# A change to a kernel

A Trainium2 kernel in Tile for eight cores. Each change is traced through the code before it is run; then its result is given, and at the end why.

## The inputs

From the reference program:

~~~python
kernel_name = 'mk_adj_resnorm_d2_adj_r2_2e3fe5'
~~~

The reference program's inputs, by name, type and shape, before any split over the cores:

~~~text
x: bfloat16 [5120, 64]
adj: bfloat16 [5120, 5120]
L0_gnn_W_u: bfloat16 [64, 64]
L0_gnn_diag_u: bfloat16 [2048]
L0_gnn_par_u: bfloat16 [2]
L0_gnn_W_i: bfloat16 [64, 64]
L0_gnn_diag_i: bfloat16 [3072]
L0_gnn_par_i: bfloat16 [2]
L0_gnn_ln_gamma: bfloat16 [64]
L0_gnn_ln_beta: bfloat16 [64]
L1_gnn_weights: bfloat16 [4, 64, 64]
L1_gnn_bias: bfloat16 [64]
~~~

## The kernel

This version passes the check below.

~~~python
import concourse.bass as bass
from concourse import mybir
from concourse.masks import make_identity
BF = mybir.dt.bfloat16
F32 = mybir.dt.float32
ALU = mybir.AluOpType
AX = mybir.AxisListType
ACTF = mybir.ActivationFunctionType
GROUPS = [list(range(8))]
EPS = 1e-5
def input_shard_spec():
    ax = ("core_a", "core_b", "hbm")
    return {"adj": (None, ax), "x": (ax, None)}
class Chains:
    def __init__(self, fill=None):
        self.tasks = []
        self.fill = fill
    def add(self, eng, ns, fn, *deps, prio=0):
        ns = ns if isinstance(ns, tuple) else (ns,)
        engs = (eng,) if len(ns) == 1 else tuple(eng)
        self.tasks.append((dict(zip(engs, ns)), fn, deps, prio))
        return len(self.tasks) - 1
    def emit(self):
        free, done, ran, left = {}, {}, {}, list(range(len(self.tasks)))
        def hop(d, eng):
            if ran[d] == eng:
                return {"P": 0, "A": 34}.get(eng, 127)
            return 200 if ran[d] == "P" else 140
        while left:
            cand = []
            for i in left:
                engs, fn, deps, _ = self.tasks[i]
                if all(d in done for d in deps):
                    cand.append(min(
                        (max([free.get(e, 0)] + [done[d] + hop(d, e) for d in deps]) + ns, ns, i, e)
                        for e, ns in engs.items()))
            cand = [(end - ns, i, e, ns) for end, ns, i, e in cand]
            t0, i0, e0, _ = min(cand)
            near = 60 if e0 == "P" else 10
            _, i, t, eng, ns = min((self.tasks[i][3], i, t, e, ns)
                                   for t, i, e, ns in cand if t <= t0 + near and e == e0)
            left.remove(i)
            engs, fn, _, _ = self.tasks[i]
            if eng == "P" and self.fill and free.get("P", 0) and t - free["P"] > 150:
                self.fill(int((t - free["P"] - 100) / 40))
            done[i] = free[eng] = t + ns
            ran[i] = eng
            if len(engs) > 1:
                fn(eng)
            else:
                fn()
def kernel(tc, ins, outs):
    nc = tc.nc
    adj, x, out = ins["adj"], ins["x"], outs[0]
    ENG = {getattr(mybir.EngineType, e) for e in ("PE", "DVE", "Activation", "Pool", "SP")}
    def rows_view(ap2d, m):
        return ap2d.rearrange("(r m p) c -> m p r c", p=128, m=5)[m]
    with tc.sbuf_pool(name="sb", bufs=1) as sb, tc.psum_pool(name="ps", bufs=1) as ps, tc.manual_schedule(engines=ENG):
        V, S, T, G = nc.vector, nc.scalar, nc.tensor, nc.gpsimd
        w2 = sb.tile([64, 2, 64], BF, name="w2")
        Ai = [sb.tile([128, 8, 384], BF, name=f"Ai{m}") for m in range(5)]
        Au = [sb.tile([128, 8, 256], BF, name=f"Au{m}") for m in range(5)]
        xo = sb.tile([128, 5, 64], BF, name="xo")
        dg = sb.tile([40, 128], BF, name="dg")
        par = sb.tile([128, 2, 2], BF, name="par")
        def piece(buf, view, m, lo, hi):
            nc.sync.dma_start(out=buf[m][:, lo:hi, :], in_=rows_view(view, m)[:, lo:hi, :])
        pid = V.partition_id()
        eps = sb.tile([128, 1], F32, name="eps")
        V.memset(eps[:], EPS)
        warm = sb.tile([128, 1], F32, name="warm")
        S.activation(out=warm[:], in_=eps[:], func=ACTF.Abs_reciprocal_sqrt)
        G.dma_start(out=w2[:, 0, :], in_=ins["L0_gnn_W_u"][:, :])
        G.dma_start(out=w2[:, 1, :], in_=ins["L0_gnn_W_i"][:, :])
        G.dma_start(out=dg[16:40, :], in_=ins["L0_gnn_diag_i"][:].rearrange("(g p) -> g p", p=128))
        S.dma_start(out=par[:, 0, :], in_=ins["L0_gnn_par_u"][:].partition_broadcast(128))
        S.dma_start(out=par[:, 1, :], in_=ins["L0_gnn_par_i"][:].partition_broadcast(128))
        adj_u, adj_i = adj[:, 0:256], adj[:, 256:640]
        nc.sync.dma_start(out=xo[:].rearrange("p j f -> p (j f)"), in_=x[:, :].rearrange("(p j) f -> p (j f)", j=5))
        piece(Au, adj_u, 0, 0, 4)
        nc.sync.dma_start(out=dg[0:16, :], in_=ins["L0_gnn_diag_u"][:].rearrange("(g p) -> g p", p=128))
        piece(Au, adj_u, 0, 4, 8)
        piece(Au, adj_u, 1, 0, 8)
        piece(Au, adj_u, 2, 0, 8)
        piece(Au, adj_u, 3, 0, 4)
        def items_of(pid):
            return [nc.s_assert_within(v, 0, 1, skip_runtime_bounds_check_because="0 or 1 for every pid in 0..7")
                    for v in (pid >> 2, ((pid + 1) >> 2) - ((pid + 1) >> 3))]
        item = [bass.ds(i, 1) for i in items_of(pid)]
        idb = sb.tile([128, 128], BF, name="idb")
        make_identity(nc, idb[:])
        sel = sb.tile([40, 5], BF, name="sel")
        V.tensor_copy(out=sel[:], in_=idb[0:40, bass.ds(pid * 5, 5)])
        gam = sb.tile([128, 64], BF, name="gam")
        bet = sb.tile([128, 64], BF, name="bet")
        bia = sb.tile([128, 1, 64], BF, name="bia")
        wl = sb.tile([64, 2, 64], BF, name="wl")
        wl2 = sb.tile([128, 2, 64], BF, name="wl2")
        cc1 = sb.tile([128, 2], F32, name="cc1")
        V.memset(cc1[0:64, 0:1], 1.0)
        V.memset(cc1[64:128, 0:1], 2.0)
        V.memset(cc1[0:64, 1:2], 0.0)
        V.memset(cc1[64:128, 1:2], 4.0)
        x1p = sb.tile([128, 5, 128], BF, name="x1p")
        G.memset(x1p[64:128], 0.0)
        def center(E, out_ap, in_ap, n, name, lo=0, hi=128):
            c = sb.tile([128, n], F32, name=f"cs_{name}")[lo:hi, :]
            V.tensor_reduce(out=c, in_=in_ap, op=ALU.add, axis=AX.X)
            E.tensor_scalar_mul(out=c, in0=c, scalar1=-1.0 / 64)
            for j in range(n):
                E.tensor_scalar_add(out=out_ap[:, j, :], in0=in_ap[:, j, :], scalar1=c[:, j:j + 1])
        w2c = sb.tile([64, 2, 2, 64], BF, name="w2c")
        V.tensor_scalar_add(out=w2c[:, :, 1, :], scalar1=-1.0 / 64,
                            in0=idb[0:64, 0:64].rearrange("p (o f) -> p o f", o=1).to_broadcast([64, 2, 64]))
        ws = sb.tile([64, 2], F32, name="ws")
        V.tensor_reduce(out=ws[:], in_=w2[:], op=ALU.add, axis=AX.X)
        V.tensor_scalar_mul(out=ws[:], in0=ws[:], scalar1=-1.0 / 64)
        for j, i in enumerate(item):
            V.tensor_scalar_add(out=w2c[:, j, 0, :], in0=w2[:, i, :].rearrange("p j f -> p (j f)"), scalar1=ws[:, i])
        def dummies(n):
            w = ps.tile([128, 64], F32, name="wrm", tag="tac")
            for _ in range(n):
                T.matmul(w[:], lhsT=idb[:], rhs=idb[:, 0:64], start=True, stop=True)
        ATi = [sb.tile([128, 3, 8, 128], BF, name=f"ATi{m}") for m in range(5)]
        ATu = [sb.tile([128, 2, 8, 128], BF, name=f"ATu{m}") for m in range(5)]
        e_own = [sb.tile([128, n, 64], BF, name=f"e_own{n}") for n in (2, 3)]
        e_all = [sb.tile([128, 8, n, 64], BF, name=f"e_all{n}") for n in (2, 3)]
        ki, ku = [2, 3, 4], [0, 1]
        pairs = (("tp0", "tp1"), ("acc3", "acc4"), ("acc0", "acc1"))
        def Acol(m, d, k):
            return Au[m][:, d, 128 * k:128 * k + 128] if k < 2 else Ai[m][:, d, 128 * (k - 2):128 * (k - 1)]
        def transposes(m, ks, AT, k0, tags, evacs, ds=range(8)):
            n, nd, H = len(ks), len(ds), len(tags)
            R = 128 // H
            pl = [ps.tile([128, n, nd, R], BF, name="pth", tag=t) for t in tags]
            for i, k in enumerate(ks):
                for j, d in enumerate(ds):
                    a = Acol(m, d, k)
                    for h in range(H):
                        s = slice(R * h, R * h + R)
                        T.transpose(pl[h][:, i, j, :], a[s, :], idb[s, s])
            for h in range(H):
                dst = AT[m][:, ks[0] - k0:ks[0] - k0 + n, ds[0]:ds[0] + nd, R * h:R * h + R]
                src = pl[h][:]
                if nd == 8:
                    dst, src = dst.rearrange("p k d c -> p (k d) c"), src.rearrange("p k d c -> p (k d) c")
                if evacs[h] == "v":
                    V.tensor_copy(out=dst, in_=src)
                else:
                    S.copy(out=dst, in_=src)
        def S1(t, m, ks, k0, ds=range(8)):
            for d in ds:
                for k in ks:
                    T.matmul(t[:, k - k0, :], lhsT=Acol(m, d, k), rhs=e_all[m >= 2][:, d, m - 2 * (m >= 2), :],
                             start=(m == 0 and d == 0 and k == ks[0]), stop=(m == 4 and d == 7),
                             skip_group_check=True)
        def AT(k, m, d):
            return ATu[m][:, k, d, :] if k < 2 else ATi[m][:, k - 2, d, :]
        def unit(acc, m, k, b, first, last):
            for d in range(8):
                T.matmul(acc[m][:, d, :], lhsT=AT(k, m, d), rhs=b(k), start=(first and d == 0),
                         stop=last, skip_group_check=True)
        cls = ((0, slice(0, 2)), (1, slice(2, 5)))
        xT = sb.tile([64, 128, 5], BF, name="xT")
        pxt = ps.tile([64, 5, 128], BF, name="pxt", tag="acc3")
        psd = ps.tile([128, 5], F32, name="psd", tag="acc4")
        pe_ = [ps.tile([128, n, 2, 64], F32, name="pe_", tag=t) for n, t in ((2, "acc2"), (3, "acc1"))]
        xc = sb.tile([128, 5, 64], F32, name="xc")
        sc = sb.tile([128, 2], F32, name="sc")
        sd = sb.tile([128, 5], F32, name="sd")
        for j in range(5):
            T.transpose(pxt[:, j, :], xo[:, j, :], idb[:])
        T.matmul(psd[:], lhsT=dg[:], rhs=sel[:], start=True, stop=True)
        S.copy(out=xT[:].rearrange("f p j -> f j p"), in_=pxt[:])
        V.tensor_mul(out=sc[:], in0=par[:, :, 0], in1=par[:, :, 1])
        for j, ms in enumerate((slice(0, 1), slice(1, 5))):
            V.tensor_scalar_mul(out=sd[:, ms], in0=psd[:, ms], scalar1=sc[:, item[j]])
        xTr = xT[:].rearrange("f p j -> f (p j)")
        for j, ms in cls:
            for m in range(ms.start, ms.stop):
                T.matmul(pe_[j][:, m - ms.start, :, :], lhsT=xTr[:, 128 * m:128 * m + 128],
                         rhs=w2c[:, int(m > 0), :, :], start=(m == ms.start), stop=True, skip_group_check=True)
            S.copy(out=xc[:, ms, :], in_=pe_[j][:, :, 1, :])
            for i in range(ms.stop - ms.start):
                m = ms.start + i
                V.scalar_tensor_tensor(out=e_own[j][:, i, :], in0=pe_[j][:, i, 0, :], scalar=sd[:, m:m + 1],
                                       in1=xc[:, m, :], op0=ALU.mult, op1=ALU.add)
            if j == 0:
                V.tensor_copy(out=Au[3][0:1, 4, 0:2], in_=e_own[0][0:1, 1, 0:2])
        def T_users(m):
            transposes(m, ku, ATu, 0, pairs[m % 3], "va")
        T_users(0)
        dummies(12)
        with tc.collective(replica_groups=GROUPS, shared_outs=[e[:] for e in e_all], sems=2) as cc:
            for j in range(2):
                cc.remote_dma_broadcast_einops(e_all[j][:], e_own[j][:], remote_sem=cc.sems[j],
                                               repeat="R p m f -> S p R m f")
            for j in range(2):
                cc.wait_inc(cc.sems[j], 16, acquire=[e_all[j][:]])
        piece(Au, adj_u, 3, 4, 8)
        for m in range(4, 5):
            piece(Au, adj_u, m, 0, 8)
        for m in range(4):
            for h in ((0, 8),) if m < 2 else ((0, 4), (4, 8)):
                piece(Ai, adj_i, m, *h)
        for d in range(0, 8, 2):
            piece(Ai, adj_i, 4, d, d + 2)
        bt = sb.tile([128, 5, 64], BF, name="bt")
        b2 = lambda k: bt[:, k, :]
        tau = ps.tile([128, 2, 64], F32, name="tau", tag="tac")
        T_users(1)
        T_users(2)
        S1(tau, 0, ku, 0)
        S1(tau, 1, ku, 0)
        S1(tau, 2, ku, 0)
        T_users(3)
        S1(tau, 3, ku, 0)
        S1(tau, 4, ku, 0)
        V.tensor_copy(out=bt[:, 0:2, :], in_=tau[:])
        T_users(4)
        xb = sb.tile([128, 5, 64], F32, name="xb")
        betc = sb.tile([128, 1, 64], F32, name="betc")
        wst = [sb.tile([n, 1, 64], F32, name=f"wst{i}") for i, n in enumerate((64, 128, 128))]
        wc0 = sb.tile([128, 1, 64], BF, name="wc0")
        wc1 = sb.tile([128, 1, 64], BF, name="wc1")
        bic = sb.tile([128, 1, 64], BF, name="bic")
        wq = sb.tile([128, 1, 64], BF, name="wq")
        def const_bias():
            center(V, bic[:], bia[:], 1, "bia")
        def const_b0():
            V.memset(wc0[64:128], 0.0)
            V.tensor_sub(out=wst[0][:, 0, :], in0=wl[:, 0, :], in1=wl[:, 1, :])
            V.tensor_add(out=wst[0][:, 0, :], in0=wst[0][:, 0, :], in1=idb[0:64, 0:64])
            center(V, wc0[0:64], wst[0][:], 1, "w0", 0, 64)
        def const_b1():
            lo = slice(0, 64)
            V.tensor_scalar_mul(out=wst[1][:, 0, :], in0=wl2[:, 0, :], scalar1=cc1[:, 0:1])
            V.scalar_tensor_tensor(out=wst[1][lo, 0, :], in0=wl2[lo, 1, :], scalar=-3.0, in1=wst[1][lo, 0, :],
                                   op0=ALU.mult, op1=ALU.add)
            center(V, wc1[:], wst[1][:], 1, "w1")
        def const_b3():
            V.tensor_scalar_mul(out=wst[2][:, 0, :], in0=wl2[:, 1, :], scalar1=cc1[:, 1:2])
            center(V, wq[:], wst[2][:], 1, "wq")
        acc, tac = [], None
        def users_units(m):
            acc.append(ps.tile([128, 8, 64], F32, name=f"acc{m}", tag=f"acc{m}"))
            for k in ku:
                unit(acc, m, k, b2, first=(k == 0), last=False)
        def T_items(m, h, pair):
            transposes(m, ki, ATi, 2, pairs[pair], "va", range(4 * h, 4 * h + 4))
        for m in range(3):
            users_units(m)
        for m in range(4):
            T_items(m, 0, 0)
            T_items(m, 1, 1)
            if tac is None:
                tac = ps.tile([128, 3, 64], F32, name="tac", tag="tac")
            S1(tac, m, ki, 2)
            if m == 0:
                V.memset(gam[0:1, 0:2], 0.0)
                G.dma_start(out=gam[:], in_=ins["L0_gnn_ln_gamma"][:].partition_broadcast(128))
                G.dma_start(out=bet[:], in_=ins["L0_gnn_ln_beta"][:].partition_broadcast(128))
                G.dma_start(out=bia[:, 0, :], in_=ins["L1_gnn_bias"][:].partition_broadcast(128))
                w4 = ins["L1_gnn_weights"]
                G.dma_start(out=wl[:], in_=w4[0:3:2, :, :].rearrange("a i o -> i a o"))
                G.dma_start(out=wl2[0:64, :, :], in_=w4[1:4:2, :, :].rearrange("a i o -> i a o"))
                G.dma_start(out=wl2[64:128, :, :], in_=w4[2:4, :, :].rearrange("a i o -> i a o"))
        for d in range(0, 8, 2):
            S1(tac, 4, ki, 2, range(d, d + 2))
            if d == 2:
                T_items(4, 0, 0)
        V.tensor_copy(out=bt[:, 2:5, :], in_=tac[:])
        T_items(4, 1, 1)
        center(V, betc[:], bet[:].rearrange("p (o f) -> p o f", o=1), 1, "bet")
        for j in range(5):
            V.scalar_tensor_tensor(out=xb[:, j, :], in0=xc[:, j, :], scalar=2.0, in1=betc[:, 0, :],
                                   op0=ALU.mult, op1=ALU.add)
        const_b3()
        X = sb.tile([128, 5, 3, 64], BF, name="X")
        Q = sb.tile([128, 5, 64], BF, name="Q")
        rv = {s: [sb.tile([128, 8, 64], BF, name=f"rv{s}_{m}") for m in range(5)] for s in (2, 3, 4, 5)}
        og = [sb.tile([32, 8, 4, 64], BF, name=f"og{m}") for m in range(5)]
        stat = sb.tile([128, 8, 5], F32, name="stat")
        junk = sb.tile([128, 5, 64], BF, name="junk")
        gh = sb.tile([128, 5, 64], F32, name="gh")
        junk2 = sb.tile([128, 5, 64], F32, name="junk2")
        y2 = sb.tile([128, 5, 64], F32, name="y2")
        zzT = sb.tile([128, 5, 128], BF, name="zzT")
        oo = [sb.tile([128, 64], BF, name=f"oo{m}") for m in range(5)]
        SS, RS, RR, GS, SS2, RS2, RR2, NB = range(8)
        def st(m, i, n=1):
            return stat[:, i, m:m + n]
        ch = Chains()
        bank = dict(enumerate(acc))
        shared = [r[:] for q in rv.values() for r in q] + [o[:] for o in og]
        with tc.collective(replica_groups=GROUPS, shared_outs=shared, sems=25) as cc:
            def sem(s, m):
                return cc.sems[5 * (s - 2) + m]
            def send(s, m, after, both=False):
                P = sb.tile([128, 8, 64], BF, name=f"P{s}_{m}")
                def push():
                    cc.remote_dma_broadcast_einops(rv[s][m][:], P[:], remote_sem=sem(s, m),
                                                   rearrange="R p S f -> S p R f")
                engs = ("AV", (478, 598)) if both else ("A", (478, ))
                if not isinstance(after, dict):
                    pieces = [(P[:], m, after)]
                else:
                    engs = ("AV", (270, 300))
                    pieces = [(P[:, 4 * h:4 * h + 4, :], (m, h), after[h]) for h in range(2)]
                e = [ch.add(*engs, lambda eng="A", o=o, i=i: copy_on(eng, o, bank[i][:]), *a, prio=-1)
                     for o, i, a in pieces]
                g = ch.add("G", 100, push, *e)
                n = ch.add(f"N{s}{m}", 680, lambda: cc.wait_inc(sem(s, m), 16, acquire=[rv[s][m][:]]), g)
                return e, n
            def copy_on(eng, out_ap, in_ap):
                if eng == "A":
                    S.copy(out=out_ap, in_=in_ap)
                else:
                    V.tensor_copy(out=out_ap, in_=in_ap)
            def new_bank(m, shape, name):
                bank[m] = ps.tile(shape, F32, name=name, tag=f"acc{m}")
            def h_unit(m, k):
                if k == 0:
                    new_bank(m, [128, 8, 64], f"acc{m}")
                unit(bank, m, k, b2, first=(k == 0), last=(k == 4))
            def h_units(m):
                after = [ch.add("P", 264, lambda m=m, k=k: h_unit(m, k)) for k in ((ku + ki) if m > 2 else ki)]
                evacd[m], arrive[m] = send(2, m, after)
            def fold_pe(m):
                new_bank(m, [128, 64], f"hps{m}")
                for r in range(8):
                    T.matmul(bank[m][:], lhsT=idb[:], rhs=rv[2][m][:, r, :], start=(r == 0), stop=(r == 7))
            arrive, evacd, hfold = {}, {}, {}
            def h_fold(m):
                hfold[m] = ch.add("P", 264, lambda m=m: fold_pe(m), arrive[m], *evacd[m], prio=-1)
            for m in range(3):
                h_units(m)
            for m in range(3):
                h_fold(m)
            for m in (3, 4):
                h_units(m)
                h_fold(m)
            x1, bank_free = {}, {"tac": ()}
            for m in range(5):
                f = hfold[m]
                g = ch.add("V", 143, lambda m=m: V.tensor_tensor_reduce(
                    out=gh[:, m, :], in0=bank[m][:], in1=gam[:], scale=-1.0 / 64, scalar=0.0, op0=ALU.mult, op1=ALU.add,
                    accum_out=st(m, GS)), f)
                a = ch.add("A", 200, lambda m=m: S.activation(out=junk[:, m, :], in_=bank[m][:], func=ACTF.Square,
                                                              accum_out=st(m, SS)), f, g)
                bank_free[m] = (a, g)
                g = ch.add("V", 163, lambda m=m: V.tensor_scalar(
                    out=gh[:, m, :], in0=gh[:, m, :], scalar1=-64.0, scalar2=st(m, GS), op0=ALU.mult, op1=ALU.add), g)
                a = ch.add("A", 190, lambda m=m: S.activation(out=st(m, RR), in_=st(m, SS), func=ACTF.Abs_reciprocal_sqrt,
                                                              bias=eps[:], scale=1.0 / 64), a)
                y = ch.add("V", 196, lambda m=m: V.scalar_tensor_tensor(
                    out=y2[:, m, :], in0=gh[:, m, :], scalar=st(m, RR), in1=xb[:, m, :],
                    op0=ALU.mult, op1=ALU.add), a, g)
                a = ch.add("V", 143, lambda m=m: V.tensor_tensor_reduce(
                    out=junk2[:, m, :], in0=y2[:, m, :], in1=y2[:, m, :], scale=1.0, scalar=0.0, op0=ALU.mult,
                    op1=ALU.add, accum_out=st(m, SS2)), y)
                a = ch.add("A", 190, lambda m=m: S.activation(out=st(m, RR2), in_=st(m, SS2), func=ACTF.Abs_reciprocal_sqrt,
                                                              bias=eps[:], scale=1.0 / 64), a)
                x1[m] = ch.add("V", 135, lambda m=m: V.tensor_mul(
                    out=X[:, m, 0, :], in0=y2[:, m, :], in1=st(m, RR2).to_broadcast([128, 64])), a)
            def step(s, b, ready, mo, early, groups, split):
                order = [(m, k) for k, c in enumerate(early) for m in mo[:c]]
                i = 0
                for g in groups:
                    order += [(m, k) for k in range(5) for m in mo[i:i + g] if (m, k) not in order]
                    i += g
                tail = [(m, k) for m, k in order if m == split][len(early):] if groups[-1] == 1 and split == mo[-1] else []
                seq = []
                for m, k in order:
                    if m != split:
                        seq.append((m, k, None))
                    elif (m, k) not in tail:
                        seq += [(m, k, 0), (m, k, 1)]
                seq += [(m, k, h) for h in range(2) for m, k in tail]
                n, out, units = {}, {}, {}
                def go(m, k, h):
                    i = m if h is None else (m, h)
                    n[i] = n.get(i, 0) + 1
                    if n[i] == 1:
                        if h is None:
                            new_bank(m, [128, 8, 64], f"acc{s}_{m}")
                        else:
                            bank[i] = ps.tile([128, 4, 64], F32, name=f"acc{s}_{m}{h}", tag=f"acc{m}" if h else "tac")
                    for d in range(8) if h is None else range(4 * h, 4 * h + 4):
                        T.matmul(bank[i][:, d if h is None else d % 4, :], lhsT=AT(k, m, d), rhs=b(k),
                                 start=(n[i] == 1 and d in (0, 4 * (h or 0))), stop=(n[i] == 5), skip_group_check=True)
                for m, k, h in seq:
                    u = units.setdefault(m, {}).setdefault(h, [])
                    u.append(ch.add("P", 264 if h is None else 132, lambda m=m, k=k, h=h: go(m, k, h), ready[k],
                                    *bank_free["tac" if h == 0 else m]))
                    if sum(map(len, units[m].values())) == (5 if h is None else 10):
                        e, out[m] = send(s, m, u if h is None else units[m], s != 4)
                        if h is None:
                            bank_free[m] = e
                        else:
                            bank_free["tac"], bank_free[m] = e[:1], e
                return out
            def fold(out_ap, r):
                with nc.allow_low_precision(reason="fp32 fold, rounded once to the bf16 matmul operand"):
                    V.tensor_reduce(out=out_ap, in_=r[:].rearrange("p r f -> p f r"), op=ALU.add, axis=AX.X)
            def folds(s, arrived, dst):
                return {m: ch.add("V", 602, lambda m=m: fold(dst(m), rv[s][m]), arrived[m]) for m in arrived}
            M5 = MO = list(range(5))
            arrived = step(3, lambda k: X[:, k, 0, :], x1, M5, [5, 5], [2, 1, 1, 1], 0)
            z1 = folds(3, arrived, lambda m: X[:, m, 1, :])
            free = {}
            def x1T():
                free["px"] = ps.tile([64, 5, 128], BF, name="px", tag="tp0")
                for m in range(5):
                    T.transpose(free["px"][:, m, :], X[:, m, 0, :], idb[:])
            x1_T = ch.add("P", 330, x1T, *x1.values())
            x1_T = ch.add("AV", (584, 400), lambda e: copy_on(e, x1p[0:64], free["px"][:]), x1_T, z1[4])
            w0 = ch.add("V", 1100, const_b0, x1[4])
            wb = ch.add("V", 550, const_bias, w0, z1[4])
            arrived = step(4, lambda k: X[:, k, 1, :], z1, M5, [5, 3], [1] * 5, 0)
            z2 = folds(4, arrived, lambda m: X[:, m, 2, :])
            w1 = ch.add("V", 1150, const_b1, z1[4])
            free["tp0"] = (x1_T,)
            q, zz = {}, {}
            for m in M5:
                tag = ("tp1", "tp0")[m % 2]
                pz = {}
                def z_T(m=m, tag=tag, pz=pz):
                    ch.fill = None
                    pz[0] = ps.tile([128, 128], F32, name=f"pz{m}", tag=tag)
                    T.matmul(pz[0][:], lhsT=X[:, m, 1:3, :].rearrange("p a f -> p (a f)"), rhs=idb[:],
                             start=True, stop=True)
                def z_q(m=m, tag=tag, pz=pz):
                    pz[1] = ps.tile([128, 64], F32, name=f"pq{m}", tag=tag)
                    T.matmul(pz[1][:], lhsT=zzT[:, m, :], rhs=wq[:, 0, :], start=True, stop=True)
                a = ch.add("P", 66, z_T, z2[m], *free.get(tag, ()), prio=-1)
                zz[m] = ch.add("AV", (160, 200), lambda e, m=m, pz=pz: copy_on(e, zzT[:, m, :], pz[0][:]), a)
                a = ch.add("P", 33, z_q, zz[m], prio=-1)
                q[m] = ch.add("AV", (160, 135), lambda e, m=m, pz=pz: copy_on(e, Q[:, m, :], pz[1][:]), a)
                free[tag] = (q[m],)
            arrived = step(5, lambda k: Q[:, k, :], q, MO, [5, 5], [2, 1, 1, 1], 4)
            def y_head(out_ap, m, first, last, skip):
                T.matmul(out_ap, lhsT=idb[:], rhs=bic[:, 0, :], start=first, stop=False, skip_group_check=skip)
                T.matmul(out_ap, lhsT=zzT[:, m, :], rhs=wc1[:, 0, :], start=False, stop=False, skip_group_check=skip)
                T.matmul(out_ap, lhsT=x1p[:, m, :], rhs=wc0[:, 0, :], start=False, stop=last, skip_group_check=skip)
            def y_bank(m):
                new_bank(m, [128, 64], f"yps{m}")
                y_head(bank[m][:], m, True, False, False)
            def y_fold(m):
                for r in range(8):
                    T.matmul(bank[m][:], lhsT=idb[:], rhs=rv[5][m][:, r, :], start=False, stop=(r == 7))
            def normalize(m, src, dep, n=1):
                a = ch.add("A", 190, lambda: S.activation(out=st(m, RR, n), in_=st(m, SS, n), func=ACTF.Abs_reciprocal_sqrt,
                                                          bias=eps[:], scale=1.0 / 64), *dep)
                def fin(e, c):
                    if e == "A":
                        S.activation(out=oo[c][:], in_=src(c), func=ACTF.Copy, scale=st(c, RR))
                    else:
                        V.tensor_mul(out=oo[c][:], in0=src(c), in1=st(c, RR).to_broadcast([128, 64]))
                    cc.remote_dma_broadcast_einops(
                        og[c][:], oo[c][:].rearrange_multi_partition("(q a) f -> q a f", a=4), remote_sem=sem(6, c),
                        repeat="R q a f -> S q R a f")
                for c in range(m, m + n):
                    ch.add("AV", (230, 140), lambda e, c=c: fin(e, c), a)
            for m in MO:
                h = ch.add("P", 99, lambda m=m: y_bank(m), x1_T, zz[m], wb, w1, *bank_free[m])
                a = ch.add("P", 264, lambda m=m: y_fold(m), arrived[m], h)
                a = ch.add("A", 200, lambda m=m: S.activation(
                    out=junk[:, m, :], in_=bank[m][:], func=ACTF.Square, accum_out=st(m, SS)), a)
                normalize(m, lambda m: bank[m][:], [a])
            ch.emit()
            for m in MO:
                cc.wait_inc(sem(6, m), 16, acquire=[og[m][:]])
        for m, e in zip(MO, (nc.sync, nc.scalar, nc.sync, nc.scalar, nc.sync)):
            rows = out[:, :].rearrange("(r t q a) c -> t q r (a c)", r=8, t=5, a=4)[m]
            e.dma_start(out=rows, in_=og[m][:].rearrange("q r a f -> q r (a f)"))
~~~

## The check

Each version is built for the chip and then run in the instruction-level simulator with its race detector on. The run must end, and the outputs must be finite and agree with the reference within bounds. A version can fail by a data race, a semaphore race, a deadlock, NaN or inf, wrong values, a read of memory that it has not written, or a refusal by the build. The simulator fills memory that was never written with NaN and refuses most reads of bytes that still belong to an earlier tile. Tile gives a tile its slot at its first write; tiles of one tag take their slots in the order in which the code first writes them, while other ready work may be reordered; a deadlock over slots is found when the kernel is built.

## Change 1, to the kernel above

~~~diff
--- before.py
+++ after.py
@@ -340,6 +340,7 @@
             for m in (3, 4):
                 h_units(m)
                 h_fold(m)
+            last = {}
             x1, bank_free = {}, {"tac": ()}
             for m in range(5):
                 f = hfold[m]
@@ -394,6 +395,7 @@
                     u.append(ch.add("P", 264 if h is None else 132, lambda m=m, k=k, h=h: go(m, k, h), ready[k],
                                     *bank_free["tac" if h == 0 else m]))
                     if sum(map(len, units[m].values())) == (5 if h is None else 10):
+                        last[s] = u[-1:]
                         e, out[m] = send(s, m, u if h is None else units[m], s != 4)
                         if h is None:
                             bank_free[m] = e
@@ -409,33 +411,40 @@
             arrived = step(3, lambda k: X[:, k, 0, :], x1, M5, [5, 5], [2, 1, 1, 1], 0)
             z1 = folds(3, arrived, lambda m: X[:, m, 1, :])
             free = {}
-            def x1T():
-                free["px"] = ps.tile([64, 5, 128], BF, name="px", tag="tp0")
-                for m in range(5):
-                    T.transpose(free["px"][:, m, :], X[:, m, 0, :], idb[:])
-            x1_T = ch.add("P", 330, x1T, *x1.values())
-            x1_T = ch.add("AV", (584, 400), lambda e: copy_on(e, x1p[0:64], free["px"][:]), x1_T, z1[4])
             w0 = ch.add("V", 1100, const_b0, x1[4])
             wb = ch.add("V", 550, const_bias, w0, z1[4])
             arrived = step(4, lambda k: X[:, k, 1, :], z1, M5, [5, 3], [1] * 5, 0)
             z2 = folds(4, arrived, lambda m: X[:, m, 2, :])
             w1 = ch.add("V", 1150, const_b1, z1[4])
-            free["tp0"] = (x1_T,)
+            def x1T(m):
+                if m == 0:
+                    free["px"] = ps.tile([64, 4, 128], F32, name="px", tag="tac")
+                T.matmul(free["px"][:, m, :], lhsT=X[:, m, 0, :], rhs=idb[:], start=(m == 0), stop=True,
+                         skip_group_check=True)
+            x1_T = [ch.add("P", 66, lambda m=m: x1T(m), *last[4], *bank_free["tac"]) for m in range(4)]
+            x1_T = ch.add("AV", (478, 598), lambda e: copy_on(e, x1p[0:64, 0:4, :], free["px"][:]), *x1_T, prio=1)
+            bank_free["tac"] = (x1_T,)
             q, zz = {}, {}
             for m in M5:
                 tag = ("tp1", "tp0")[m % 2]
                 pz = {}
                 def z_T(m=m, tag=tag, pz=pz):
                     ch.fill = None
-                    pz[0] = ps.tile([128, 128], F32, name=f"pz{m}", tag=tag)
-                    T.matmul(pz[0][:], lhsT=X[:, m, 1:3, :].rearrange("p a f -> p (a f)"), rhs=idb[:],
-                             start=True, stop=True)
+                    pz[0] = ps.tile([128, 2, 128], F32, name=f"pz{m}", tag=tag)
+                    if m == 4:
+                        T.matmul(pz[0][0:64, 1, :], lhsT=X[:, m, 0, :], rhs=idb[:], start=True, stop=True,
+                                 skip_group_check=True)
+                    T.matmul(pz[0][:, 0, :], lhsT=X[:, m, 1:3, :].rearrange("p a f -> p (a f)"), rhs=idb[:],
+                             start=(m < 4), stop=True, skip_group_check=True)
                 def z_q(m=m, tag=tag, pz=pz):
                     pz[1] = ps.tile([128, 64], F32, name=f"pq{m}", tag=tag)
                     T.matmul(pz[1][:], lhsT=zzT[:, m, :], rhs=wq[:, 0, :], start=True, stop=True)
                 a = ch.add("P", 66, z_T, z2[m], *free.get(tag, ()), prio=-1)
-                zz[m] = ch.add("AV", (160, 200), lambda e, m=m, pz=pz: copy_on(e, zzT[:, m, :], pz[0][:]), a)
-                a = ch.add("P", 33, z_q, zz[m], prio=-1)
+                zz[m] = ch.add("AV", (160, 200), lambda e, m=m, pz=pz: copy_on(e, zzT[:, m, :], pz[0][:, 0, :]), a)
+                if m == 4:
+                    x1_4 = ch.add("AV", (160, 200), lambda e, pz=pz: copy_on(e, x1p[0:64, 4, :], pz[0][0:64, 1, :]), a,
+                                  prio=1)
+                a = ch.add("P", 33, z_q, zz[m], *([x1_4] if m == 4 else []), prio=-1)
                 q[m] = ch.add("AV", (160, 135), lambda e, m=m, pz=pz: copy_on(e, Q[:, m, :], pz[1][:]), a)
                 free[tag] = (q[m],)
             arrived = step(5, lambda k: Q[:, k, :], q, MO, [5, 5], [2, 1, 1, 1], 4)
@@ -463,7 +472,7 @@
                 for c in range(m, m + n):
                     ch.add("AV", (230, 140), lambda e, c=c: fin(e, c), a)
             for m in MO:
-                h = ch.add("P", 99, lambda m=m: y_bank(m), x1_T, zz[m], wb, w1, *bank_free[m])
+                h = ch.add("P", 99, lambda m=m: y_bank(m), x1_T, x1_4, zz[m], wb, w1, *bank_free[m])
                 a = ch.add("P", 264, lambda m=m: y_fold(m), arrived[m], h)
                 a = ch.add("A", 200, lambda m=m: S.activation(
                     out=junk[:, m, :], in_=bank[m][:], func=ACTF.Square, accum_out=st(m, SS)), a)
~~~

### Trace

1. Hunks in order:
- `last = {}` is added before the x1 loop.
- `step` records `last[s] = u[-1:]` at each send.
- The old `x1T` (tag "tp0", bf16, five transposes) and `free["tp0"] = (x1_T,)` go. A new `x1T(m)` for m = 0..3 writes `px`, [64, 4, 128] F32, tag "tac". One copy moves it to `x1p[0:64, 0:4, :]`, and `bank_free["tac"]` becomes that copy.
- `pz` becomes [128, 2, 128] F32. At m = 4 a second matmul writes `pz[0][0:64, 1, :]`, and the main matmul takes `start=(m < 4)`. A new task `x1_4` copies slice 1 to `x1p[0:64, 4, :]`, and `z_q` at m = 4 depends on it.
- `y_bank` depends on `x1_T` and `x1_4`.

2. `last[4]`: `step(4, ...)` has `groups=[1]*5`, so its sends come in order m = 0, 1, 2, 3, 4 and the final `last[4]` is a one-element list with the last P task of m = 4. The key exists before `*last[4]` is evaluated, since `step(4, ...)` is called above it. `last` is only mutated inside `step`, so it needs no `nonlocal`. This closes.

3. Space of `px`: 4 x 128 x 4 = 2048 bytes per partition, exactly one bank. Each matmul writes 128 columns at byte 512·m, inside that bank. `pz` is 2 x 128 x 4 = 1024 bytes, also within one bank. PSUM tags are padded to a bank, so no tag grows.

4. Who holds "tac" before `px`? In step 4 `split` is 0, so `bank[(0, 0)]` is the "tac" tile, and after the send `bank_free["tac"] = e[:1]`, its half-0 evacuation. The four `x1T` tasks depend on that and on `last[4]`. Step 5, with split 4, takes "tac" for `(4, 0)` and depends on `*bank_free["tac"]`, now `(x1_T,)`, the copy of `px`. Can it be first written before `px` is read? No: `emit` calls a function only when all its deps are in `done`. No slot cycle follows.

5. Could `x1T(1)` be emitted before `x1T(0)` allocates `px`? The four have the same deps, cost and engine, so their candidate times are equal, and the pick is `min` over (prio, index, ...). Index order gives 0, 1, 2, 3. Closed.

6. Bits in `px`: m = 0 has `start=True`, which clears the bank on quadrants 0 and 1, the only ones written (64 partitions). For m = 1, 2, 3 with `start=False` the target columns 128..511 are clear in those quadrants, so they overwrite. Each is a single matmul with rhs the identity, giving `X[:, m, 0, :]` transposed: [64, 128]. The copy reads all 64 x 512 written values. Correct.

7. Operands: lhsT [128, 64] BF, rhs [128, 128] BF, output F32 in PSUM, free size 128. All legal. The copies are on A or V, PSUM to bf16 SBUF. `x1p[64:128]` still comes from `G.memset`.

8. Dropping `free["tp0"]`: the loop's first tp0 user is m = 1 through `free.get(tag, ())`. The older tp0 tiles are the user and item transposes, evacuated before `ch` starts, and Tile orders the slot's reuse. No reader of the old `px` remains. Closed.

9. The `pz` loop for m < 4: m = 0 on tp1, m = 1 on tp0, m = 2 on tp1, m = 3 on tp0, m = 4 on tp1. For m = 0..3 the main matmul has `start=True` over 128 partitions, clears all four quadrants and writes columns 0..127. `zz[m]` reads `pz[0][:, 0, :]`. `z_q` then takes the same tag with `pq`, [128, 64], `start=True`: bits of the whole bank are cleared in all quadrants, then set on columns 0..63. These trips are right.

10. Trip m = 4, tag tp1. The previous tenant is `pq2`, whose reader `q[2]` is a dep through `free["tp1"]`. State left in the bank: quadrants 0..3, columns 0..63 set, holding Q for m = 2.
- First instruction: `T.matmul(pz[0][0:64, 1, :], ..., start=True)`. It writes partitions 0..63, so the clear covers quadrants 0 and 1 only. Columns 128..255 are then set there.
- Second: `T.matmul(pz[0][:, 0, :], ..., start=(m < 4))`, which is `start=False`, on partitions 0..127, columns 0..127.

Does the first start clear what the second needs? The Trainium skill (PSUM) states that the zero region on trn2 is the 2 KiB bank times only the 32-partition quadrants that the matmul writes. So in quadrants 2 and 3 columns 0..63 keep their set bits.

11. Result in the second matmul: partitions 0..63 are clear and overwritten correctly. Partitions 64..127, columns 64..127, are clear since `pq2`'s start, so they are overwritten. Partitions 64..127, columns 0..63, have the bit set: the new value is added to `pq2`'s. Is there any full-height start on tp1 between `pq2` and `pz4`? `pz3` and `pq3` are on tp0, and nothing else uses tp1 here. So the stale sum stays on every schedule.

12. Where it goes: `zz[4]` copies `pz[0][:, 0, :]` to `zzT[:, 4, :]`. Partitions 64..127 are the z2 half, so for rows 0..63 of block 4 z2 is replaced by z2 + Q2. `z_q` for m = 4 multiplies by `wq`, whose upper half is scaled by 4.0, so `Q[:, 4, :]` is wrong, and step 5 spreads it over many output rows. `y_head` at m = 4 also reads `zzT` with `wc1`. Q2 is a real product of the same order as the signal, finite and far above rounding.

13. Would it count as a stale read instead? The only reader of the old bytes is the PSUM accumulation itself. The later copy reads bytes that `pz4` has written. With the written-bits followed, the sum is formed and is finite.

14. `x1_4` and `zz[4]` may run on A and V over one bank; they are two reads of one tile, and Tile serialises same-bank access within a tensor. `z_q` at m = 4 depends on both before `pq4` takes the slot. `y_bank` waits for `x1_T` and `x1_4`. These close.

15. Weighing: tag handover, sizes and deps hold. The certain fault is the half-height start before a full-height `start=False`, which leaves `pq2`'s bits in quadrants 2 and 3. Forecast: finite outputs that differ from the reference, with a stale-read refusal as the lesser possibility.

Verdict before the run: it gives wrong values (chance of passing: 5 in 100).

### Result

The version read memory that it had not written, or went out of bounds.

~~~text
concourse.bass_interp.WorkerFailure: Worker process crashed during simulation: 1 (exit code 1), 2 (exit code 1), 4 (exit code 1), 6 (exit code 1), 7 (exit code 1), 8 (exit code 1)
Worker 1 raised RuntimeError: Attempt to read data for psum tensor pz4_1867 (id: 75) accessed memory that's potentially conflicting with
- pq2_1815 (line 440, id: 69)
(The other workers' errors are in this exception's `raised`, and on stderr.)
~~~

## Trying a fix

Steps 10 and 11 found this fault: `pz4` reads the `pq2` values on tp1 because its full-height matmul adds in quadrants 2 and 3. The message names exactly these two tiles. The repair must give the clearing start to the full-height matmul and issue it first.

~~~diff
--- before.py
+++ after.py
@@ -432,9 +432,9 @@
                     ch.fill = None
                     pz[0] = ps.tile([128, 2, 128], F32, name=f"pz{m}", tag=tag)
+                    T.matmul(pz[0][:, 0, :], lhsT=X[:, m, 1:3, :].rearrange("p a f -> p (a f)"), rhs=idb[:],
+                             start=True, stop=True, skip_group_check=True)
                     if m == 4:
-                        T.matmul(pz[0][0:64, 1, :], lhsT=X[:, m, 0, :], rhs=idb[:], start=True, stop=True,
+                        T.matmul(pz[0][0:64, 1, :], lhsT=X[:, m, 0, :], rhs=idb[:], start=False, stop=True,
                                  skip_group_check=True)
-                    T.matmul(pz[0][:, 0, :], lhsT=X[:, m, 1:3, :].rearrange("p a f -> p (a f)"), rhs=idb[:],
-                             start=(m < 4), stop=True, skip_group_check=True)
                 def z_q(m=m, tag=tag, pz=pz):
                     pz[1] = ps.tile([128, 64], F32, name=f"pq{m}", tag=tag)
~~~

The first matmul of `pz4` now clears the bank's bits in all four quadrants and overwrites columns 0..127. The second finds columns 128..255 clear in quadrants 0 and 1, so it overwrites too, as the later writes of `px` do. Sizes, tags and dependencies stay the same. The remaining risk is a fault in the handover of "tac" or in the later output path that the early stop hid, but none is visible in the printed code. Chance of passing: 91 in 100.

The patched version passed the check.

The run confirms that the reordered pair of starts passes the simulator's check; the patched version was not run on a chip. The patch cures the fault, because the full-height matmul now clears the bits of quadrants 2 and 3 itself and overwrites there. It adds no wait and gives up no part of the change. The statement above that the repair must also issue this matmul first is too strong. With `start=True` it could come second as well: a start clears bits and not data, and nothing is added to columns 128..255 afterwards. That order was not run. The printed code shows no second place to mend: in `px` all four matmuls cover the same 64 partitions.

## Why change 1 failed

The Trainium skill's PSUM page gives the deciding rule: a start clears the written-bits of its bank only on the quadrants that its matmul writes, and a matmul without a start adds wherever a bit is still set.

Before the change each `pz` tile had a single matmul over 128 partitions with `start=True`, so no earlier bits survived in its bank.

By the same page a chip would raise no error and would add the old contents to z2 of block 4 for rows 0..63, giving wrong numbers (not run).

The trace in hindsight. Steps 10 and 11, which decide the case, hold. Step 13 rightly says "The only reader of the old bytes is the PSUM accumulation itself", but its conclusion for the simulator, "the sum is formed and is finite", is false. It assumed that an accumulating matmul does not count as a read of the old tile.

The check's text says the simulator "refuses most reads of bytes that still belong to an earlier tile". An add onto set bits needs the old value, so the refusal comes at the second matmul, before `zz[4]` can copy its result. Step 15 then ranked the outcome that comes later above the one met first.

To carry over. When a `start=False` matmul writes a quadrant of a PSUM bank that the tile's earlier start matmuls did not cover, check the bits left in that quadrant. In the simulator, adding onto set bits where the bytes still belong to an earlier tile is a refused read, not a wrong value.
